# A change to a kernel

A Trainium2 kernel in raw Bass. Each change is traced through the code before it is run; then its result is given, and at the end why.

## The inputs

The reference program's inputs, by name, type and shape:

~~~text
dense_ctx: float32 [2048, 16]
ids: int32 [2048, 39]
tbl_0: float32 [1000, 32]
tbl_1: float32 [125000, 32]
tbl_2: float32 [12500, 32]
tbl_3: float32 [1250, 32]
tbl_4: float32 [1000, 32]
tbl_5: float32 [1250, 32]
tbl_6: float32 [125000, 32]
tbl_7: float32 [125000, 32]
tbl_8: float32 [1250, 32]
tbl_9: float32 [1250, 32]
tbl_10: float32 [1000, 32]
tbl_11: float32 [125000, 32]
tbl_12: float32 [1250, 32]
tbl_13: float32 [1000, 32]
tbl_14: float32 [125000, 32]
tbl_15: float32 [125000, 32]
tbl_16: float32 [1000, 32]
tbl_17: float32 [125000, 32]
tbl_18: float32 [1250, 32]
tbl_19: float32 [12500, 32]
tbl_20: float32 [1250, 32]
tbl_21: float32 [1250, 32]
tbl_22: float32 [1250, 32]
tbl_23: float32 [12500, 32]
tbl_24: float32 [12500, 32]
tbl_25: float32 [1250, 32]
tbl_26: float32 [1000, 32]
tbl_27: float32 [1250, 32]
tbl_28: float32 [1000, 32]
tbl_29: float32 [1000, 32]
tbl_30: float32 [12500, 32]
tbl_31: float32 [1250, 32]
tbl_32: float32 [12500, 32]
tbl_33: float32 [1250, 32]
tbl_34: float32 [1000, 32]
tbl_35: float32 [1000, 32]
tbl_36: float32 [1000, 32]
tbl_37: float32 [1250, 32]
tbl_38: float32 [1250, 32]
W_top1: float32 [208, 512]
b_top1: float32 [512]
W_top2: float32 [512, 256]
b_top2: float32 [256]
W_top3: float32 [256, 1]
L0_rec_W1: float32 [1521, 128]
L0_rec_W2: float32 [2496, 128]
~~~

## The kernel

This version passes the check below. Parts that the changes do not touch are left out, as marked.

~~~python
# ... lines 1 to 3 stand in the diff
F32 = mybir.dt.float32
BF16 = mybir.dt.bfloat16
I16 = mybir.dt.int16
I32 = mybir.dt.int32
ALU = mybir.AluOpType
ACT = mybir.ActivationFunctionType
P = 128
F = 39
D = 32
Q = 4
HID = 64
HALF_HID = HID // 2
FIN1 = 64
CONV2 = 128
B = 2048
TILES = B // P
CHUNKS = 2 * TILES
PAIRS = TILES // 2
PLACES = 32
HALF = PLACES // 2
SAMPLES = HALF * Q
SLICE = HALF * D
COLS = Q * SLICE
THIRDS = 3
ROWS = THIRDS * F
# ... lines 29 to 36 stand in the diff
F1A = -(-F // 4)
F1B = -(-TOP // 4)
F1 = F1A + F1B
GS = HID + F
GM = 2 * F
GROUPS = [3, 3, 2]
SPREAD = 2 * sum(GROUPS[:2])
DENSE = 16
PARTS = [slice(0, 19), slice(19, 32), slice(32, F)]
HOT = [26, 28, 29, 34, 35, 36]
N_HOT = len(HOT)
HOT_ROWS = 1000
HOT_P = 125
HOT_C = HOT_ROWS // HOT_P
HOT_TILES = TILES - 1
HOT_IDS = HOT_TILES * P
# ... lines 53 to 59 stand in the diff
ROTATION = [(0, 0, 0), (1, 2, 5), (4, 10, 12), (15, 19, 18)]
LEFT, = set(range(1, F // 2 + 1)) - {min((ROTATION[v][g] - ROTATION[u][g]) % F, (ROTATION[u][g] - ROTATION[v][g]) % F)
                                     for u, v in PRODUCTS if v < 4 for g in range(THIRDS)}
ROTATION.append((0, LEFT))
COPIES = len(ROTATION)
AGAIN = max(r for rs in ROTATION for r in rs)
XROWS = F + AGAIN
BANKS = 2
# ... lines 68 to 74 stand in the diff
SPILL_AT = [LOAD_ORDER[1], LOAD_ORDER[3], LOAD_ORDER[4]]
def hot_ids_of(n):
# ... lines 77 to 84 stand in the diff
        def sem(name):
            return ctx.enter_context(nc.semaphore(name))
        ids_tile = [sb(f"ids_tile{u}", [P, F], I32) for u in range(2)]
        emb = [sb(f"emb{u}", [P, F * D], F32) for u in range(NEMB)]
        turned = sb("turned", [P, 2, PLACES, GS], F32)
        gst = [turned[:, u] for u in range(2)]
        copies = sb("copies", [P, 2 * COPIES - 1, COLS], F32)
        x_copy = [[copies[0:ROWS, 4 * s + u if u < 4 else 8, :] for s in range(2 if u < 4 else 1)] for u in range(COPIES)]
        blocks = sb("blocks", [P, 2 * RING, SLICE], F32)
        xdiag = sb("xdiag", [P, HALF, GM], F32)
# ... lines 95 to 141 stand in the diff
                    for n, place in enumerate(HOT_PLACE)]
        hot_in = act2[0:N_HOT * TILES, 0, :].bitcast(I32)
        hot_narrow = act2[0:N_HOT * TILES, 1, :].bitcast(I16)[:, 0:P]
        hot_sum = act1[:, :, :].rearrange("p a b -> p (a b)")[:, 0:HOT_TILES * D].rearrange(
            "p (b t d) -> p b t d", b=HOT_BANKS, d=D)
        hidden = ctx.enter_context(nc.psum_tensor("hidden", [P, 2, BANKS, 512], F32))
        sums = ctx.enter_context(nc.psum_tensor("sums", [P, 4, 512], F32))
        gram = sums[:, 0:2, :]
        fin = sums[:, 2, :]
        misc = sums[:, 3, :]
        fin_conv2 = fin[:, 0:P]
        fin_final1 = fin[:, P:2 * P]
        outs2 = fin[:, 2 * P:4 * P].rearrange("p (m b) -> p m b", m=T2 // P)
# ... lines 155 to 161 stand in the diff
        hot_loaded = sem("hot_loaded")
        hot_index_loaded = [sem(f"hot_index_loaded{n}") for n in range(N_HOT)]
        hot_split = sem("hot_split")
        ones_ready = sem("ones_ready")
        hot_summed = sem("hot_summed")
        hot_copied = sem("hot_copied")
        hot_added = sem("hot_added")
# ... lines 169 to 186 stand in the diff
        copied = [[sem(f"copied{u}_{s}") for s in range(len(x_copy[u]))] for u in range(COPIES)]
        multiplied = sem("multiplied")
        hid_pairs = sem("hid_pairs")
# ... lines 190 to 198 left out
        l1_done = sem("l1_done")
        l1_act = sem("l1_act")
        l2_done = sem("l2_done")
# ... lines 202 to 215 stand in the diff
        SPILLS = 2 * len(PARTS) - 1
        N_GROUPS = len(GROUPS)
        PAIRS_A_CHUNK = STEPS * BANKS
        PAIRS_A_TILE = 2 * PAIRS_A_CHUNK
        GATHERS = F - N_HOT
# ... lines 221 to 224 left out
        def gram_places(k, chunk, j):
            n = GROUPS[j] * Q
            col = k % 2 * HALF * Q + 2 * sum(GROUPS[:j]) * Q + k // 2 * P
            group = hidden[:, j] if chunk == CHUNKS - 1 and j < 2 else gram
            return slice(col, col + 2 * n), group[:, :, 0:n * F].rearrange("p u (b i) -> p i u b", i=F)
        def late(chunk, j):
            return chunk == CHUNKS - 1 or chunk == CHUNKS - 2 and j == N_GROUPS - 1
        def gathers(tile, s):
            part = PARTS[s]
            each = len([f for f in range(part.start, part.stop) if f not in HOT])
            first = len([f for f in range(part.start, part.stop) if f not in HOT[:N_FIRST]])
            return each * (tile // 2 + 1) + (first - each if tile % 2 == 0 else 0)
        def loads_done(u, tile, k):
            return 16 * len(ROTATION[u]) * (tile + 1 if len(x_copy[u]) == 2 else 2 * tile + k + 1)
        @block.sync
# ... lines 240 to 282 stand in the diff
                             ).then_inc(ids_loaded[u], 16)
            def spill(p, u, some=range(len(PARTS))):
                tile = 2 * p + u
                if since(tile, 2) and 0 in some:
                    for v in range(COPIES):
                        for k in range(2):
                            if k or len(x_copy[v]) == 2:
# ... lines 290 to 297 stand in the diff
                            sp.wait_ge(placed, tile)
                        else:
                            sp.wait_ge(first_placed, N_FIRST)
                    if s == len(PARTS) - 1:
                        sp.wait_ge(spilled_first[u], 16 * 2 * (p + 1))
                        sp.dma_start(xt[u, F:F + AGAIN, :, :].rearrange("f h n -> (f h n)").rearrange("(a b) -> a b", a=16),
                                     xt[u, 0:AGAIN, :, :].rearrange("f h n -> (f h n)").rearrange("(a b) -> a b", a=16)
                                     ).then_inc(spilled[u], 16)
                    for h in range(2):
                        sp.dma_start(
                            xt[u, part, h, :].rearrange("f (s d) -> s f d", d=D),
                            emb[u][h::2, part.start * D:part.stop * D].rearrange("s (f d) -> s f d", d=D),
                        ).then_inc(spilled[u] if s else spilled_first[u], 16)
                if tile + 2 < TILES and len(PARTS) - 1 in some:
                    next_ids(p, u)
            def load_copies(p, u, k):
                chunk = 4 * p + 2 * u + k
# ... lines 315 to 321 stand in the diff
                        sp.wait_ge(multiplied, pairs_done(chunk - ahead, COPY_USES[v][-1], BANKS - 1))
                    elif v == 4:
                        sp.wait_ge(cleared, 3)
                    else:
                        sp.wait_ge(hot_summed, HOT_DONE[chunk])
# ... lines 327 to 342 stand in the diff
            def look_up(u, first=False, during=None):
                at = 0
                for f in range(F):
                    if f in (HOT[:N_FIRST] if first else HOT):
# ... lines 347 to 352 left out
                    s = [part.start <= f < part.stop for part in PARTS].index(True)
                    pool.indirect_dma_start(
                        out=emb[u][:, f * D:(f + 1) * D], out_offset=None, in_=tables[f],
                        in_offset=bass.IndirectOffsetOnAxis(ap=ids_tile[u][:, f:f + 1], axis=0),
                    ).then_inc(gathered[u][s], 16)
            for u in range(2):
                pool.wait_ge(ids_loaded[u], 16)
                look_up(u, u == 0)
            for p in range(PAIRS - 1):
                for u in range(2):
                    pool.wait_ge(ids_loaded[u], 16 * (p + 2))
# ... lines 364 to 367 left out
        def _(pe):
            halves = (slice(0, 64), slice(64, 128))
            def hidden_step(k, chunk, t):
                if t == 0 and since(chunk, 2):
                    pe.wait_ge(hid_turned, 2 * chunk - 2)
                for bank in range(BANKS):
                    pe.wait_ge(multiplied, pairs_done(chunk, t, bank))
                    for c in range(2):
                        at = 2 * ((PAIRS_A_CHUNK * k + BANKS * t + bank) % RING) + c
                        mm = nc.tensor.matmul(hidden[64 * c:64 * c + 64, k % 2, bank, :],
                                              w_pairs[0:ROWS, t, bank * HALF_HID:bank * HALF_HID + HID],
                                              blocks[0:ROWS, at, :], start=(t == 0), stop=(t == LAST))
                    mm.then_inc(hid_pairs, 1)
# ... lines 381 to 386 stand in the diff
                into = gram
                if chunk == CHUNKS - 1 and j < 2:
                    into = hidden[:, j]
# ... lines 390 to 394 left out
                for r in range(2 * GROUPS[j]):
                    place = 2 * sum(GROUPS[:j]) + r
                    for half in range(2):
                        rows = slice(64 * half, 64 * half + 64)
                        mm = nc.tensor.matmul(into[0:GS, half, r * GM:(r + 1) * GM],
                                              gst[k // 2][rows, 2 * place + k % 2, :],
                                              xdiag[rows, place, :], start=True, stop=True)
                mm.then_inc(gram_filled, 1)
            def final_sums(tile, u, j):
# ... lines 404 to 412 left out
                for n in range(n_all * j // 3, n_all * (j + 1) // 3):
                    if n < FH:
                        for c in halves:
                            mm = nc.tensor.matmul(fin_conv2[c, :], w_fin2[:, n, c], gram2[:, n, cols],
                                                  start=(n == 0), stop=(n == FH - 1))
                    else:
                        h = n - FH
                        c = h % 2
                        mm = nc.tensor.matmul(fin_final1[64 * c:64 * c + 64, :], w_fin1[:, h, :],
                                              gram1[:, h, cols], start=(h < 2), stop=(h >= F1 - 2))
                if j == 2:
                    mm.then_inc(fin_done, 1)
            def layer1(tile):
                pe.wait_ge(fin_out, 3 * (tile + 1))
                if since(tile, 1):
                    pe.wait_ge(y_copied, tile)
                for m in range(T1 // P):
                    for c in halves:
# ... lines 431 to 437 stand in the diff
                pe.wait_ge(l1_act, tile + 1)
                for m in range(T2 // P):
                    for c in range(T1 // P):
                        for h in halves:
                            mm = nc.tensor.matmul(outs2[h, m, :], wt2[:, c, m * P:(m + 1) * P][:, h], act1[:, c, :],
                                                  start=(c == 0), stop=(c == T1 // P - 1))
                mm.then_inc(l2_done, 1)
            def layer3(tile):
                pe.wait_ge(l2_act, tile + 1)
                for c in range(T2 // P):
                    for h in halves:
# ... lines 449 to 467 stand in the diff
                if n == 0:
                    pe.wait_ge(hot_split, 2)
                pe.wait_ge(ones_ready, HOT_C * (n + 1))
                banks = hot_banks(n)
                skip = hot_ids_of(n) - HOT_IDS
                for t in range(HOT_TILES):
                    for c in range(HOT_C):
                        mm = nc.tensor.matmul(banks[:, t // BANK_TILES, t % BANK_TILES],
                                              hot_ones[n][:, c, skip + t * P:skip + (t + 1) * P],
                                              upper[:, :, n, c, :], start=(c == 0), stop=(c == HOT_C - 1))
                for c in range(HOT_C if skip else 0):
                    for s in range(3):
# ... lines 480 to 497 stand in the diff
                    for t in range(STEPS):
                        hidden_step(k, chunk, t)
                        if t in (2, 4, 6):
# ... lines 501 to 509 left out
                        if not first:
                            tile = 2 * p - 2 + k // 2
                            if k % 2 == 0 and t == 4:
                                layer1(tile)
                            if k % 2 == 0 and t == 6:
                                layer2(tile)
# ... lines 516 to 522 stand in the diff
            gram_group(3, CHUNKS - 1, 1)
            layer1(TILES - 2)
            gram_group(3, CHUNKS - 1, 2)
            layer2(TILES - 2)
            layer3(TILES - 2)
            for j in range(3):
# ... lines 529 to 536 stand in the diff
                if since(chunk, 1):
                    act.wait_ge(hid_turned, 2 * chunk - 1)
                for bank in range(BANKS):
                    act.wait_ge(hid_pairs, pairs_done(chunk, LAST, bank))
                    for c in range(2):
                        q, other = 2 * c + bank, 2 * c + 1 - bank
                        op = nc.scalar.activation(hid_high[32 * q:32 * q + 32, :],
                                                  hidden[32 * other:32 * other + 32, k % 2, bank, :], ACT.Copy)
                op.then_inc(hid_sorted, 1)
                act.wait_ge(hid_sorted, 2 * chunk + 1)
                for q in (1, 3):
                    rows = slice(32 * q, 32 * q + 32)
                    op = nc.scalar.activation(hidden[rows, k % 2, 0, :], hidden[rows, k % 2, 1, :], ACT.Copy)
                op.then_inc(hid_sorted, 1)
            def place(tile):
                rows = emb[tile % 2][:, :].rearrange("p (f d) -> p f d", d=D)
                for n in range(N_HOT):
                    if n and HOT[n] == HOT[n - 1] + 1:
# ... lines 555 to 558 left out
            def spread_x(k, tile, chunk, part):
# ... lines 560 to 565 left out
                if since(chunk, 1):
                    act.wait_ge(gram_filled, N_GROUPS * (chunk - 1) + 2 + part)
                for q in range(Q):
                    rows = slice(32 * q, 32 * q + 32)
# ... lines 570 to 573 left out
            def gram_copy(k, tile, chunk, j):
# ... lines 575 to 585 left out
                for c in range(4):
                    rows = slice(c * SLOT, (c + 1) * SLOT)
                    copy(gram1[rows, 0:len(range(c, F, 4))], slice(c, F, 4), slice(HID, HID + SLOT))
                    rows = slice(c * SLOT, c * SLOT + TOP)
                    copy(gram1[rows, F1A:F1A + len(range(c, TOP, 4))], slice(SLOT + c, F, 4),
                         slice(HID + SLOT, GS), last_copy=(c == 3))
            def fin_half_copy(tile):
                act.wait_ge(fin_done, tile + 1)
                nc.scalar.activation(fin_half[:, :], fin_final1[64:128, :], ACT.Copy).then_inc(fin_half_out, 1)
# ... lines 595 to 604 left out
            def pair_body(p, first):
                for k in range(4):
                    chunk, tile, done = 4 * p + k, 2 * p + k // 2, 2 * p - 2 + k // 2
                    for t in range(STEPS):
                        if t == LAST:
                            sort_hidden(k, chunk)
                            if chunk == CHUNKS - 1:
                                fin_half_copy(TILES - 2)
# ... lines 613 to 623 left out
                            spread_x(k, tile, chunk, t // 2 - 2)
            act.dma_start(row_number[:, :], hot_rows).then_inc(hot_loaded, 16)
# ... lines 626 to 642 stand in the diff
                    nc.scalar.activation(emb[0][:, HOT[n] * D:(HOT[n] + 1) * D], first_rows(n), ACT.Copy).then_inc(first_placed, 1)
                if n:
                    act.wait_ge(hot_ready, n)
                nc.scalar.activation(hot_sum, hot_banks(n)[:, :, :, 2, :], ACT.Copy).then_inc(hot_copied, 1)
            act.wait_ge(hot_ready, N_HOT)
# ... lines 648 to 654 stand in the diff
            gram_copy(3, TILES - 1, CHUNKS - 1, 1)
            gram_copy(3, TILES - 1, CHUNKS - 1, 2)
            fin_half_copy(TILES - 1)
            relu1(TILES - 1)
            relu2(TILES - 1)
        @block.vector
        def _(dve):
            def turn_x(p, u):
                tile = 2 * p + u
                for s, part in enumerate(PARTS):
                    dve.wait_ge(gathered[u][s], 16 * gathers(tile, s))
                if tile:
                    dve.wait_ge(placed, tile)
                else:
                    dve.wait_ge(first_placed, N_FIRST)
                if since(tile, 2):
                    dve.wait_ge(gram_filled, 2 * N_GROUPS * (tile - 1))
                nc.vector.transpose(gst[u][:, :, HID:GS].rearrange("p r f -> p f r"),
                                    emb[u][:, :].rearrange("p (f d) -> p f d", d=D)).then_inc(xt_ready, 1)
            def two_slices(tile, bank):
                return tile[:, :].rearrange("p (c b n) -> p c b n", c=2, b=BANKS)[:, :, bank, :]
            def multiply(p, k, t):
                chunk = 4 * p + k
                u, v = PRODUCTS[t]
                for w in (u, v):
                    if COPY_USES[w][0] == t:
                        dve.wait_ge(copied[w][k % len(x_copy[w])], loads_done(w, 2 * p + k // 2, k % 2))
# ... lines 682 to 695 left out
            def copy_gram2(chunk, j):
# ... lines 697 to 699 left out
                nc.vector.tensor_copy(gram2[HID:P, 0:FH - 1, cols].rearrange("p h (u b) -> p h u b", u=2),
                                      g[0:HID, 1:F:2]).then_inc(gram2_out, 1)
# ... lines 702 to 706 left out
            def turn_hidden(k, chunk):
                for high in (1, 0):
# ... lines 709 to 711 left out
                    source = hid_high[:, :] if high else hidden[:, k % 2, 0, :]
                    nc.vector.transpose(gst[k // 2][:, k % 2::2, high * HALF_HID:high * HALF_HID + HALF_HID],
                                        source.rearrange("p (r d) -> p r d", d=D)).then_inc(hid_turned, 1)
            def final_copy(tile):
                dve.wait_ge(fin_half_out, tile + 1)
                nc.vector.tensor_tensor(z_rest[0:FIN1, :], fin_final1[0:FIN1, :], fin_half[:, :],
                                        ALU.add).then_inc(fin_out, 1)
                nc.vector.tensor_scalar(z_conv2[:, :], fin_conv2, 1.0, None, ALU.mult).then_inc(fin_out, 1)
                at = tile % 4 * 32
                nc.vector.tensor_scalar(z_rest[FIN1:FIN1 + DENSE, :], dense_rows[at:at + DENSE, tile // 4, :],
                                        1.0, None, ALU.mult).then_inc(fin_out, 1)
            def y_copy(tile):
# ... lines 724 to 736 stand in the diff
            dve.wait_ge(hot_split, 1)
            nc.vector.tensor_tensor(hot_table[:, 2], hot_table[:, 1], flat[:, 1], ALU.subtract).then_inc(hot_split, 1)
            def indices_to_ones(n):
                dve.wait_ge(hot_index_loaded[n], 16)
                for c in range(HOT_C):
                    nc.vector.tensor_scalar(hot_ones[n][:, c, :], hot_index[n], row_number[0:HOT_P, c:c + 1], None,
                                            ALU.is_equal).then_inc(ones_ready, 1)
            def add_parts(n):
                dve.wait_ge(hot_copied, n + 1)
                banks = hot_banks(n)
                nc.vector.tensor_tensor(hot_sum, banks[:, :, :, 1, :], hot_sum, ALU.add).then_inc(hot_added, 1)
# ... lines 748 to 785 stand in the diff
                for k in range(4):
                    done = 2 * p - 2 + k // 2
                    for t in range(STEPS):
                        if t == 0 and (k or not first):
                            turn_hidden((k - 1) % 4, 4 * p + k - 1)
                        of, step = (k, t + AHEAD) if t + AHEAD < STEPS else (k + 1, t + AHEAD - STEPS)
                        if step == 0 and of % 2 == 0 and not (last_pair and of == 4):
                            turn_x(p + of // 4, of // 2 % 2)
# ... lines 794 to 796 left out
                            final_copy(done)
                        if t == 3 and k % 2 and not first:
# ... lines 799 to 808 stand in the diff
            pair_body(PAIRS - 1, False, True)
            copy_gram2(CHUNKS - 2, N_GROUPS - 1)
            turn_hidden(3, CHUNKS - 1)
            final_copy(TILES - 2)
            copy_gram2(CHUNKS - 1, 0)
            copy_gram2(CHUNKS - 1, 1)
            relu(TILES - 2, l1_done, [outs1[:, m, :] for m in range(T1 // P)], bias1, act1, l1_act)
            copy_gram2(CHUNKS - 1, 2)
            relu(TILES - 2, l2_done, [outs2[:, m, :] for m in range(T2 // P)], bias2, act2, l2_act)
# ... lines 818 to 860 stand in the diff
~~~

## The check

Each version is built for the chip and then run in the instruction-level simulator with its race detector on. The run must end, and the outputs must be finite and agree with the reference within bounds. A version can fail by a data race, a semaphore race, a deadlock, NaN or inf, wrong values, a read of memory that it has not written, or a refusal by the build. The simulator fills memory that was never written with NaN and refuses most reads of bytes that still belong to an earlier tile.

## Change 1, to the kernel above

~~~diff
--- before.py
+++ after.py
@@ -1,3 +1,4 @@
+import itertools
 from contextlib import ExitStack
 import concourse.bass as bass
 from concourse import mybir
@@ -29,8 +30,6 @@
 PRODUCTS = [(0, 4), (0, 1), (0, 2), (1, 2), (0, 3), (1, 3), (2, 3)]
 STEPS = len(PRODUCTS)
 LAST = STEPS - 1
-W1T = -(-F * F // P)
-W1LAST = F * F - (W1T - 1) * P
 FH = -(-F // 2)
 SLOT = 32
 TOP = F - SLOT
@@ -53,7 +52,7 @@
 N_FIRST = 3
 BANK_TILES = 5
 HOT_BANKS = HOT_TILES // BANK_TILES
-HOT_PLACE = [0, 1, 0, 1, 2, 1][:N_HOT]
+HOT_PLACE = [0, 2, 1, 2, 1, 2][:N_HOT]
 HOT_DONE = [N_HOT - HOT_PLACE[::-1].index(u) for u in range(2)]
 T1 = 512
 T2 = 256
@@ -68,7 +67,6 @@
 PAIR = [(0, 2), (1, 3)]
 RING = 4
 AHEAD = 3
-SOONER = 4
 NEMB = 2
 COPY_USES = [[t for t, uv in enumerate(PRODUCTS) if u in uv] for u in range(COPIES)]
 LOAD_ORDER = sorted(range(COPIES), key=lambda u: COPY_USES[u][0])
@@ -77,8 +75,9 @@
     return B if n < N_FIRST else HOT_IDS
 def since(count, first):
     return count >= first
-def build(nc, dense, ids, hot_ids, hot_rows, tables, W_top1, b_top1, W_top2, b_top2, W_top3, W1, W2,
-          fold_c, to_columns_c, to_samples_c, xt, hot_t, y_out):
+N_FIN = FH * CONV2 + F1 * FIN1 + F1B * FIN1
+N_MLP = 2 * T1 + T1 // P * T2 + T1 // P + 2 * (T2 // P)
+def build(nc, dense, ids, hot_ids, hot_rows, tables, pairs, finals, layers, xt, hot_t, y_out):
     with ExitStack() as ctx:
         def sb(name, shape, dt):
             return ctx.enter_context(nc.sbuf_tensor(name, shape, dt))
@@ -95,47 +94,31 @@
         arena = sb("arena", [P, (FH + F1) * 2 * P], F32)
         gram2 = arena[:, 0:FH * 2 * P].rearrange("p (h b) -> p h b", h=FH)
         gram1 = arena[:, FH * 2 * P:].rearrange("p (h b) -> p h b", h=F1)
-        w_fin2 = sb("w_fin2", [P, FH, CONV2], F32)
-        w_fin1 = sb("w_fin1", [P, F1, FIN1], F32)
-        w_swapped = sb("w_swapped", [P, F1B, FIN1], F32)
+        weights = sb("weights", [P, N_FIN + N_MLP], F32)
+        ends = list(itertools.accumulate([0, FH * CONV2, F1 * FIN1, F1B * FIN1, T1, T1, T1 // P * T2, T1 // P, T2 // P, T2 // P]))
+        w_fin2, w_fin1, w_swapped, wt1a, wt1b, wt2, bias1, bias2, wt3 = [weights[:, a:b] for a, b in zip(ends, ends[1:])]
+        w_fin2 = w_fin2.rearrange("p (h n) -> p h n", h=FH)
+        w_fin1 = w_fin1.rearrange("p (h n) -> p h n", h=F1)
+        w_swapped = w_swapped.rearrange("p (h n) -> p h n", h=F1B)
+        wt2 = wt2.rearrange("p (m n) -> p m n", m=T1 // P)
         w_pairs = sb("w_pairs", [P, STEPS, HID + HALF_HID], F32)
         hid_high = sb("hid_high", [P, 512], F32)
-        to_columns = sb("to_columns", [P, P], F32)
-        to_samples = sb("to_samples", [P, P], F32)
         fin_half = sb("fin_half", [FIN1, P], F32)
         z_conv2 = sb("z_conv2", [P, P], F32)
         z_rest = sb("z_rest", [FIN1 + DENSE, P], F32)
         dense_rows = sb("dense_rows", [P, TILES // 4, P], F32)
-        wt1a = sb("wt1a", [CONV2, T1], F32)
-        wt1b = sb("wt1b", [FIN1 + DENSE, T1], F32)
-        wt2 = sb("wt2", [P, T1 // P, T2], F32)
         act1 = sb("act1", [P, T1 // P, P], F32)
         act2 = sb("act2", [P, T2 // P, P], F32)
-        dense_in = hid_high[:, 0:TILES * DENSE].rearrange("p (t c) -> p t c", t=TILES)
-        wt3 = sb("wt3", [P, T2 // P], F32)
-        bias1 = sb("bias1", [P, T1 // P], F32)
-        bias2 = sb("bias2", [P, T2 // P], F32)
         y_col = sb("y_col", [P, TILES], F32)
-        y_row = sb("y_row", [TILES, P], F32)
         looked_up = sb("looked_up", [P, HOT_TILES, N_HOT, D], F32)
         row_number = sb("row_number", [P, HOT_C], F32)
-        n_fold = W1T * STEPS * P // 2
-        n_w1p = W1T * 3 * HID // 2
-        fold = arena[:, 0:n_fold].bitcast(BF16).rearrange("p (t c) -> p t c", t=W1T)
-        w1_parts = arena[:, n_fold:n_fold + n_w1p].bitcast(BF16).rearrange("p (s t k) -> p s t k", s=3, t=W1T)
-        o = n_fold + n_w1p
-        w1_in = arena[:, o:o + W1T * HID].rearrange("p (t k) -> p t k", t=W1T)
-        w1_rem = arena[:, o + W1T * HID:o + 2 * W1T * HID].rearrange("p (t k) -> p t k", t=W1T)
-        o_end = o + 2 * W1T * HID
+        w_mirrored = xdiag[:, :, :].rearrange("p a b -> p (a b)")[0:ROWS, 0:STEPS * (HID + HALF_HID)].rearrange("p (t k) -> p t k", t=STEPS)
         part = N_HOT * HOT_C * D
-        words = turned[:, :, :, :].rearrange("p u r f -> p (u r f)")
-        hot_table = words[0:HOT_P, 0:3 * part].rearrange("p (s n) -> p s n", s=3)
-        upper = words[0:HOT_P, 0:3 * part].bitcast(BF16).rearrange("p (s n c d h) -> p s n c d h", s=3, n=N_HOT, c=HOT_C, h=2)
+        hot_table = weights[0:HOT_P, 0:3 * part].rearrange("p (s n) -> p s n", s=3)
+        upper = weights[0:HOT_P, 0:3 * part].bitcast(BF16).rearrange("p (s n c d h) -> p s n c d h", s=3, n=N_HOT, c=HOT_C, h=2)
         upper = upper[:, :, :, :, :, 1]
         some = blocks[:, :, :].rearrange("p a b -> p (a b)").bitcast(I16)
-        rest = words[:, 3 * part:].bitcast(I16)
-        hot_index = [(some[0:HOT_P, n * B:n * B + hot_ids_of(n)] if n < 4 else
-                      rest[0:HOT_P, (n - 4) * HOT_IDS:(n - 3) * HOT_IDS]) for n in range(N_HOT)]
+        hot_index = [some[0:HOT_P, n % 4 * B:n % 4 * B + hot_ids_of(n)] for n in range(N_HOT)]
         ones_places = [copies[0:HOT_P, 0:4, :].rearrange("p a b -> p (a b)"),
                        copies[0:HOT_P, 4:8, :].rearrange("p a b -> p (a b)"), arena[0:HOT_P, :]]
         hot_ones = [ones_places[place].bitcast(BF16)[:, 0:HOT_C * hot_ids_of(n)].rearrange("p (c n) -> p c n", c=HOT_C)
@@ -155,7 +138,6 @@
         outs1 = misc[:, :].rearrange("p (m b) -> p m b", m=T1 // P)
         ids_loaded = [sem(f"ids_loaded{u}") for u in range(2)]
         gathered = [[sem(f"gathered{u}_{s}") for s in range(len(PARTS))] for u in range(NEMB)]
-        consts_loaded = sem("consts_loaded")
         hot_in_loaded = sem("hot_in_loaded")
         hot_cast = sem("hot_cast")
         hot_stored = sem("hot_stored")
@@ -169,18 +151,13 @@
         hot_ready = sem("hot_ready")
         placed = sem("placed")
         first_placed = sem("first_placed")
-        fold_loaded = sem("fold_loaded")
         w1_loaded = sem("w1_loaded")
         fin_loaded = sem("fin_loaded")
         fin_weights = sem("fin_weights")
         mlp_loaded = sem("mlp_loaded")
-        zeroed = sem("zeroed")
-        w1_split = sem("w1_split")
-        w_folded = sem("w_folded")
         w_ready = sem("w_ready")
+        dense_loaded = sem("dense_loaded")
         cleared = sem("cleared")
-        dense_turned = sem("dense_turned")
-        dense_ready = sem("dense_ready")
         xt_ready = sem("xt_ready")
         spilled_first = [sem(f"spilled_first{u}") for u in range(2)]
         spilled = [sem(f"spilled{u}") for u in range(2)]
@@ -202,14 +179,12 @@
         l2_act = sem("l2_act")
         y_done = sem("y_done")
         y_copied = sem("y_copied")
-        y_turned = sem("y_turned")
-        y_ready = sem("y_ready")
         stored = sem("stored")
         def hot_banks(n):
-            place = hidden[:, :, :, :].rearrange("p u b c -> p (u b) c") if n % 2 else sums
+            place = hidden[:, :, :, :].rearrange("p u b c -> p (u b) c") if n % 2 == 0 else sums
             return place[:, 0:HOT_BANKS, 0:BANK_TILES * 3 * D].rearrange("p b (t s d) -> p b t s d", s=3, d=D)
         def first_rows(n):
-            place = hidden[:, 1, 0, :] if n % 2 else sums[:, HOT_BANKS - 1, :]
+            place = hidden[:, 1, 0, :] if n % 2 == 0 else sums[:, HOT_BANKS - 1, :]
             return place[:, BANK_TILES * 3 * D:BANK_TILES * 3 * D + D]
         ids_t = ids.rearrange("(t p) f -> t p f", p=P)
         block = ctx.enter_context(nc.Block())
@@ -240,43 +215,17 @@
         def _(sp):
             sp.dma_start(ids_tile[0][:, :], ids_t[0]).then_inc(ids_loaded[0], 16)
             sp.dma_start(hot_in, hot_ids.rearrange("n (t p) -> (n t) p", p=P)).then_inc(hot_in_loaded, 16)
-            sp.wait_ge(zeroed, 1)
+            sp.dma_start(w_pairs[0:ROWS, :, :], pairs[0]).then_inc(w1_loaded, 16)
+            sp.dma_start(w_mirrored, pairs[1]).then_inc(w1_loaded, 16)
             sp.wait_ge(hot_cast, 1)
             sp.dma_start(hot_t.rearrange("n (t p) -> (n t) p", p=P), hot_narrow).then_inc(hot_stored, 16)
             sp.wait_ge(hot_stored, 16)
             for n in range(N_HOT):
+                if n >= 4:
+                    sp.wait_ge(ones_ready, HOT_C * (n - 3))
                 sp.dma_start(hot_index[n], hot_t[n, B - hot_ids_of(n):].partition_broadcast(HOT_P)).then_inc(hot_index_loaded[n], 16)
-                if n == 0:
-                    w1_hid = W1[0:(W1T - 1) * P, 0:HID].rearrange("(t p) k -> p t k", p=P)
-                    sp.dma_start(w1_in[:, 0:W1T - 1, :], w1_hid).then_inc(w1_loaded, 16)
-                    sp.dma_start(w1_in[0:W1LAST, W1T - 1, :], W1[(W1T - 1) * P:F * F, 0:HID]).then_inc(w1_loaded, 16)
-            sp.dma_start(ids_tile[1][:, :], ids_t[1]).then_inc(ids_loaded[1], 16)
-            def load_w2():
-                sp.wait_ge(zeroed, 4)
-                sp.dma_start(w_fin2[:, 0:FH - 1, :],
-                             W2[0:(FH - 1) * P, :].rearrange("(h p) n -> p h n", p=P)).then_inc(fin_loaded, 16)
-                sp.dma_start(w_fin2[0:HID, FH - 1, :], W2[(FH - 1) * P:F * HID, :]).then_inc(fin_loaded, 16)
-            def load_weights():
-                w1_fin = W1[:, HID:HID + FIN1].rearrange("(i j) k -> j i k", j=F)
-                for c in range(4):
-                    rows = slice(c * SLOT, (c + 1) * SLOT)
-                    top = slice(c * SLOT, c * SLOT + TOP)
-                    n = len(range(c, F, 4))
-                    n_top = len(range(c, TOP, 4))
-                    sp.dma_start(w_fin1[rows, 0:n, :], w1_fin[0:SLOT, c::4, :]).then_inc(fin_loaded, 16)
-                    sp.dma_start(w_fin1[top, F1A:F1A + n_top, :],
-                                 w1_fin[SLOT:F, SLOT + c::4, :]).then_inc(fin_loaded, 16)
-                    sp.dma_start(w_swapped[rows, 0:n_top, :],
-                                 w1_fin[SLOT + c::4, 0:SLOT, :].rearrange("i j k -> j i k")).then_inc(fin_loaded, 16)
-                with nc.allow_non_contiguous_dma(reason="a few hundred words"):
-                    sp.dma_start(wt3[:, :], W_top3.rearrange("(m p) n -> p (m n)", p=P)).then_inc(mlp_loaded, 16)
-                    sp.dma_start(bias1[:, :], b_top1.rearrange("(m p) -> p m", p=P)).then_inc(mlp_loaded, 16)
-                    sp.dma_start(bias2[:, :], b_top2.rearrange("(m p) -> p m", p=P)).then_inc(mlp_loaded, 16)
-                sp.dma_start(wt1a[:, :], W_top1[FIN1:FIN1 + CONV2, :]).then_inc(mlp_loaded, 16)
-                sp.dma_start(wt1b[0:FIN1, :], W_top1[0:FIN1, :]).then_inc(mlp_loaded, 16)
-                sp.dma_start(wt1b[FIN1:FIN1 + DENSE, :],
-                             W_top1[FIN1 + CONV2:FIN1 + CONV2 + DENSE, :]).then_inc(mlp_loaded, 16)
-                sp.dma_start(wt2[:, :, :], W_top2.rearrange("(m p) n -> p m n", p=P)).then_inc(mlp_loaded, 16)
+                if n == 3:
+                    sp.dma_start(ids_tile[1][:, :], ids_t[1]).then_inc(ids_loaded[1], 16)
             def next_ids(p, u):
                 sp.wait_ge(gathered[u][len(PARTS) - 1], 16 * gathers(2 * p + u, len(PARTS) - 1))
                 sp.dma_start(ids_tile[u][:, :], ids_t[bass.ds(2 * p + 2 + u, 1)].rearrange("o p f -> (o p) f")
@@ -290,8 +239,6 @@
                                 sp.wait_ge(copied[v][k % len(x_copy[v])], loads_done(v, tile - 2, k))
                 for s in some:
                     part = PARTS[s]
-                    if s == 1 and tile == 0:
-                        load_w2()
                     sp.wait_ge(gathered[u][s], 16 * gathers(tile, s))
                     if s == 1:
                         if tile:
@@ -315,7 +262,7 @@
                 if k == 0:
                     sp.wait_ge(spilled[u], 16 * SPILLS * (p + 1))
                 for v in LOAD_ORDER:
-                    if v in SPILL_AT and k == 1 and SOONER <= chunk // 2 + 1 < TILES:
+                    if v in SPILL_AT and k == 1 and chunk // 2 + 1 < TILES and (chunk > 1 or v != SPILL_AT[-1]):
                         spill((chunk // 2 + 1) // 2, 1 - u, [SPILL_AT.index(v)])
                     ahead = len(x_copy[v])
                     if since(chunk, ahead):
@@ -327,16 +274,21 @@
                     for g, r in enumerate(ROTATION[v]):
                         sp.dma_start(x_copy[v][k % ahead][g::THIRDS, :],
                                      xt[u, r:r + F, k, :]).then_inc(copied[v][k % ahead], 16)
+                if chunk == 1:
+                    spill(0, 1, [len(PARTS) - 1])
             for tile in range(TILES):
                 p, u = tile // 2, tile % 2
-                if tile < SOONER:
+                if tile == 0:
                     spill(p, u)
                 load_copies(p, u, 0)
                 if tile == 1:
-                    load_weights()
+                    sp.wait_ge(hot_summed, N_HOT)
+                    sp.dma_start(weights[:, 0:N_FIN], finals).then_inc(fin_loaded, 16)
                 load_copies(p, u, 1)
-            sp.wait_ge(y_ready, 1)
-            sp.dma_start(y_out.rearrange("(t p) c -> t (p c)", p=P), y_row[:, :]).then_inc(stored, 16)
+                if tile == 1:
+                    sp.dma_start(weights[:, N_FIN:], layers).then_inc(mlp_loaded, 16)
+            sp.wait_ge(y_copied, TILES)
+            sp.dma_start(y_out, y_col[:, :]).then_inc(stored, 16)
             sp.wait_ge(stored, 16)
         @block.gpsimd
         def _(pool):
@@ -381,6 +333,8 @@
             def gram_group(k, chunk, j):
                 if j == 0:
                     pe.wait_ge(hid_turned, 2 * chunk + 2)
+                    if chunk == 0:
+                        pe.wait_ge(hot_ready, N_HOT)
                 if j in (0, 2):
                     pe.wait_ge(xdiag_ready, 2 * chunk + 1 + j // 2)
                 group = N_GROUPS * chunk + j
@@ -431,7 +385,7 @@
                         nc.tensor.matmul(outs1[c, m, :], wt1a[:, m * P:(m + 1) * P][:, c], z_conv2[:, :],
                                          start=True, stop=False)
                     for c in halves:
-                        mm = nc.tensor.matmul(outs1[c, m, :], wt1b[:, m * P:(m + 1) * P][:, c], z_rest[:, :],
+                        mm = nc.tensor.matmul(outs1[c, m, :], wt1b[0:FIN1 + DENSE, m * P:(m + 1) * P][:, c], z_rest[:, :],
                                               start=False, stop=True)
                 mm.then_inc(l1_done, 1)
             def layer2(tile):
@@ -449,19 +403,7 @@
                         mm = nc.tensor.matmul(misc[h, 0:1], act2[:, c, h], wt3[:, c:c + 1],
                                               start=(c == 0), stop=(c == T2 // P - 1))
                 mm.then_inc(y_done, 1)
-            def fold_weights():
-                pe.wait_ge(w1_split, 5)
-                pe.wait_ge(fold_loaded, 16)
-                for m in range(STEPS):
-                    for s in range(3):
-                        for r in range(W1T):
-                            mm = nc.tensor.matmul(misc[:, m * HID:(m + 1) * HID], fold[:, r, m * P:(m + 1) * P],
-                                                  w1_parts[:, s, r, :], start=(s == 0 and r == 0),
-                                                  stop=(s == 2 and r == W1T - 1))
-                mm.then_inc(w_folded, 1)
             def look_up(n):
-                if n == 1:
-                    pe.wait_ge(dense_ready, 1)
                 if n >= 2:
                     pe.wait_ge(hot_ready, n - 1)
                     pe.wait_ge(first_placed, min(n - 1, N_FIRST))
@@ -480,18 +422,11 @@
                         mm = nc.tensor.matmul(first_rows(n), hot_ones[n][:, c, 0:P], upper[:, s, n, c, :],
                                               start=(c == 0 and s == 0), stop=(c == HOT_C - 1 and s == 2))
                 mm.then_inc(hot_summed, 1)
-            pe.wait_ge(consts_loaded, 48)
-            for t in range(TILES):
-                mm = nc.tensor.matmul(hidden[0:DENSE, t // 8, t // 4 % 2, (t % 4) * P:(t % 4 + 1) * P],
-                                      dense_in[:, t, :], to_columns[:, :], start=True, stop=True)
-            mm.then_inc(dense_turned, 1)
             for n in range(N_HOT):
-                if n == 3:
-                    fold_weights()
                 look_up(n)
-            pe.wait_ge(hot_ready, N_HOT)
+            pe.wait_ge(hot_ready, N_HOT - 1)
             pe.wait_ge(first_placed, N_FIRST)
-            pe.wait_ge(w_ready, 2)
+            pe.wait_ge(w_ready, 1)
             def pair_body(p, first):
                 for k in range(4):
                     chunk = 4 * p + k
@@ -516,7 +451,7 @@
                             if k % 2 and t == 2:
                                 layer3(tile)
             pair_body(0, True)
-            pe.wait_ge(mlp_loaded, 16 * 7)
+            pe.wait_ge(mlp_loaded, 16)
             for p in range(1, PAIRS):
                 pair_body(p, False)
             gram_group(3, CHUNKS - 1, 0)
@@ -529,8 +464,6 @@
                 final_sums(TILES - 1, 1, j)
             for layer in (layer1, layer2, layer3):
                 layer(TILES - 1)
-            pe.wait_ge(y_copied, TILES)
-            nc.tensor.matmul(fin[0:TILES, 0:P], y_col[:, :], to_samples[:, :], start=True, stop=True).then_inc(y_turned, 1)
         @block.scalar
         def _(act):
             def sort_hidden(k, chunk):
@@ -626,17 +559,7 @@
             for n, f in enumerate(HOT):
                 act.dma_start(hot_table[:, 0, n * HOT_C * D:(n + 1) * HOT_C * D],
                               tables[f].rearrange("(p c) d -> p (c d)", c=HOT_C)).then_inc(hot_loaded, 16)
-            act.dma_start(to_columns[:, :], to_columns_c).then_inc(consts_loaded, 16)
-            act.dma_start(to_samples[:, :], to_samples_c).then_inc(consts_loaded, 16)
-            act.dma_start(dense_in, dense.rearrange("(t p) c -> p t c", p=P)).then_inc(consts_loaded, 16)
-            act.wait_ge(hot_index_loaded[1], 16)
-            act.dma_start(fold, fold_c).then_inc(fold_loaded, 16)
-            act.wait_ge(dense_turned, 1)
-            for c in range(4):
-                op = nc.scalar.activation(
-                    dense_rows[32 * c:32 * c + DENSE, :, :].rearrange("p (a b) n -> p a b n", a=2),
-                    hidden[0:DENSE, :, :, c * P:(c + 1) * P], ACT.Copy)
-            op.then_inc(dense_ready, 1)
+            act.dma_start(dense_rows[:, :, :], dense).then_inc(dense_loaded, 16)
             for n in range(N_HOT):
                 act.wait_ge(hot_summed, n + 1)
                 if n < N_FIRST:
@@ -648,7 +571,7 @@
             place(1)
             act.wait_ge(cleared, 3)
             pair_body(0, True)
-            act.wait_ge(mlp_loaded, 16 * 7)
+            act.wait_ge(mlp_loaded, 16)
             for p in range(1, PAIRS):
                 pair_body(p, False)
             gram_copy(3, TILES - 1, CHUNKS - 1, 0)
@@ -724,13 +647,13 @@
                 dve.wait_ge(y_done, tile + 1)
                 nc.vector.tensor_scalar(y_col[:, bass.ds(tile, 1)], misc[:, 0:1], 1.0, None,
                                         ALU.mult).then_inc(y_copied, 1)
-            nc.vector.memset(w1_in[96:P, W1T - 1, :], 0.0).then_inc(zeroed, 1)
-            nc.vector.memset(w_fin2[:, FH - 1, :], 0.0).then_inc(zeroed, 1)
-            nc.vector.memset(w_fin1[:, :, :], 0.0).then_inc(zeroed, 1)
-            nc.vector.memset(w_swapped[:, :, :], 0.0).then_inc(zeroed, 1)
+            nc.vector.memset(arena[:, (FH - 1) * 2 * P:], 0.0).then_inc(cleared, 1)
             dve.wait_ge(hot_in_loaded, 16)
             nc.vector.tensor_copy(hot_narrow, hot_in).then_inc(hot_cast, 1)
-            nc.vector.memset(arena[:, o_end:], 0.0).then_inc(cleared, 1)
+            nc.vector.memset(x_copy[4][0], 0.0).then_inc(cleared, 1)
+            dve.wait_ge(w1_loaded, 32)
+            nc.vector.tensor_tensor(w_pairs[0:ROWS, :, :], w_pairs[0:ROWS, :, :], w_mirrored, ALU.add).then_inc(w_ready, 1)
+            nc.vector.memset(xdiag[:, :, :], 0.0).then_inc(cleared, 1)
             dve.wait_ge(hot_loaded, 16 * (N_HOT + 1))
             flat = upper.rearrange("p s n c d -> p s (n c d)")
             nc.vector.tensor_tensor(hot_table[:, 1], hot_table[:, 0], flat[:, 0], ALU.subtract).then_inc(hot_split, 1)
@@ -748,38 +671,14 @@
                 dve.wait_ge(hot_added, n + 1)
                 nc.vector.tensor_tensor(looked_up[:, :, n, :].rearrange("p (b t) d -> p b t d", b=HOT_BANKS),
                                         banks[:, :, :, 0, :], hot_sum, ALU.add).then_inc(hot_ready, 1)
-            indices_to_ones(0)
-            dve.wait_ge(w1_loaded, 32)
-            nc.vector.tensor_copy(w1_parts[:, 0], w1_in).then_inc(w1_split, 1)
-            dve.wait_ge(w1_split, 1)
-            nc.vector.tensor_tensor(w1_rem, w1_in, w1_parts[:, 0], ALU.subtract).then_inc(w1_split, 1)
-            dve.wait_ge(w1_split, 2)
-            nc.vector.tensor_copy(w1_parts[:, 1], w1_rem).then_inc(w1_split, 1)
-            dve.wait_ge(w1_split, 3)
-            nc.vector.tensor_tensor(w1_in, w1_rem, w1_parts[:, 1], ALU.subtract).then_inc(w1_split, 1)
-            dve.wait_ge(w1_split, 4)
-            nc.vector.tensor_copy(w1_parts[:, 2], w1_in).then_inc(w1_split, 1)
-            indices_to_ones(1)
-            nc.vector.memset(xdiag[:, :, :], 0.0).then_inc(cleared, 1)
-            nc.vector.memset(x_copy[4][0], 0.0).then_inc(cleared, 1)
-            dve.wait_ge(hot_summed, 1)
-            indices_to_ones(2)
-            add_parts(0)
-            dve.wait_ge(hot_summed, 2)
-            indices_to_ones(3)
-            add_parts(1)
-            dve.wait_ge(w_folded, 1)
-            folded = misc[:, 0:STEPS * HID].rearrange("p (m k) -> p m k", k=HID)
-            nc.vector.tensor_copy(w_pairs[:, :, 0:HID], folded).then_inc(w_ready, 1)
-            nc.vector.tensor_copy(w_pairs[:, :, HID:], folded[:, :, 0:HALF_HID]).then_inc(w_ready, 1)
-            indices_to_ones(4)
-            add_parts(2)
-            dve.wait_ge(hot_summed, 4)
-            indices_to_ones(5)
+            for n in range(3):
+                indices_to_ones(n)
             for n in range(3, N_HOT):
-                add_parts(n)
+                add_parts(n - 3)
+                dve.wait_ge(hot_summed, n - 1)
+                indices_to_ones(n)
             def add_swapped():
-                dve.wait_ge(fin_loaded, 16 * 14)
+                dve.wait_ge(fin_loaded, 16)
                 nc.vector.tensor_tensor(w_fin1[:, F1A - F1B:F1A, :], w_fin1[:, F1A - F1B:F1A, :], w_swapped[:, :, :],
                                         ALU.add).then_inc(fin_weights, 1)
             def pair_body(p, first, last_pair):
@@ -799,10 +698,15 @@
                             y_copy(done)
                         if t == 0 and k == 3 and first:
                             add_swapped()
+            turn_x(0, 0)
             dve.wait_ge(ones_ready, HOT_C * N_HOT)
-            turn_x(0, 0)
+            for n in range(N_HOT - 3, N_HOT - 1):
+                add_parts(n)
             for t in range(AHEAD):
                 multiply(0, 0, t)
+                if t == 1:
+                    add_parts(N_HOT - 1)
+            dve.wait_ge(dense_loaded, 16)
             pair_body(0, True, False)
             for p in range(1, PAIRS - 1):
                 pair_body(p, False, False)
@@ -818,43 +722,59 @@
             y_copy(TILES - 2)
             final_copy(TILES - 1)
             y_copy(TILES - 1)
-            dve.wait_ge(y_turned, 1)
-            nc.vector.tensor_copy(y_row[:, :], fin[0:TILES, 0:P]).then_inc(y_ready, 1)
-def constants():
+def layouts(W1, W2, W_top1, b_top1, W_top2, b_top2, W_top3, dense):
     import numpy as np
-    fold = np.zeros((W1T * P, STEPS * P), "bfloat16")
-    def pair(i, j, column):
-        fold[i * F + j, column] = fold[j * F + i, column] = 1
+    order = [32 * (2 * h + q) + 2 * (2 * sum(GROUPS[:j]) + r) + k for k in range(2) for j in range(len(GROUPS))
+             for h in range(2) for r in range(2 * GROUPS[j]) for q in range(2)]
+    numbers = np.full((P, HOT_C), -1, "float32")
+    numbers[0:HOT_P] = np.arange(HOT_ROWS).reshape(HOT_P, HOT_C)
+    w1 = W1.reshape(F, F, HID + FIN1)
+    pairs = np.zeros((2, ROWS, STEPS, HID + HALF_HID), "float32")
     for t, (u, v) in enumerate(PRODUCTS):
         for g in range(min(len(ROTATION[u]), len(ROTATION[v]))):
             for i in range(F):
-                pair((i + ROTATION[u][g]) % F, (i + ROTATION[v][g]) % F, t * P + THIRDS * i + g)
-    fold = np.ascontiguousarray(fold.reshape(W1T, P, STEPS * P).transpose(1, 0, 2))
-    order = [32 * (2 * h + q) + 2 * (2 * sum(GROUPS[:j]) + r) + k for k in range(2) for j in range(len(GROUPS))
-             for h in range(2) for r in range(2 * GROUPS[j]) for q in range(2)]
-    to_columns = np.eye(P, dtype="float32")[:, order]
-    numbers = np.full((P, HOT_C), -1, "float32")
-    numbers[0:HOT_P] = np.arange(HOT_ROWS).reshape(HOT_P, HOT_C)
-    return fold, to_columns, np.ascontiguousarray(to_columns.T), numbers
+                a, b = (i + ROTATION[u][g]) % F, (i + ROTATION[v][g]) % F
+                for side, row in enumerate([w1[a, b], w1[b, a]][0:1 if a == b else 2]):
+                    pairs[side, THIRDS * i + g, t, 0:HID] = row[0:HID]
+                    pairs[side, THIRDS * i + g, t, HID:] = row[0:HALF_HID]
+    fin2 = np.zeros((FH, P, CONV2), "float32")
+    fin2.reshape(FH * P, CONV2)[0:F * HID] = W2
+    fin1 = np.zeros((P, F1, FIN1), "float32")
+    swapped = np.zeros((P, F1B, FIN1), "float32")
+    w1_fin = w1[:, :, HID:]
+    for c in range(4):
+        n, n_top = len(range(c, F, 4)), len(range(c, TOP, 4))
+        fin1[c * SLOT:(c + 1) * SLOT, 0:n] = w1_fin[c::4, 0:SLOT].transpose(1, 0, 2)
+        fin1[c * SLOT:c * SLOT + TOP, F1A:F1A + n_top] = w1_fin[SLOT + c::4, SLOT:F].transpose(1, 0, 2)
+        swapped[c * SLOT:(c + 1) * SLOT, 0:n_top] = w1_fin[0:SLOT, SLOT + c::4]
+    finals = np.concatenate([fin2.transpose(1, 0, 2).reshape(P, -1), fin1.reshape(P, -1), swapped.reshape(P, -1)], 1)
+    top1 = np.zeros((2, P, T1), "float32")
+    top1[0] = W_top1[FIN1:FIN1 + CONV2]
+    top1[1, 0:FIN1] = W_top1[0:FIN1]
+    top1[1, FIN1:FIN1 + DENSE] = W_top1[FIN1 + CONV2:]
+    layers = np.concatenate([top1[0], top1[1], W_top2.reshape(T1 // P, P, T2).transpose(1, 0, 2).reshape(P, -1),
+                             b_top1.reshape(-1, P).T, b_top2.reshape(-1, P).T, W_top3.reshape(-1, P).T], 1)
+    rows = np.zeros((4, SLOT, TILES // 4, P), "float32")
+    rows[:, 0:DENSE] = dense.reshape(TILES // 4, 4, P, DENSE)[:, :, order].transpose(1, 3, 0, 2)
+    return order, {"hot_rows": numbers, "pairs": pairs, "finals": np.ascontiguousarray(finals),
+                   "layers": np.ascontiguousarray(layers), "dense_rows": rows.reshape(P, TILES // 4, P)}
 def kernel(**inputs):
     import numpy as np
     import concourse.bacc as bacc
     from concourse.bass_utils import run_bass_kernel_spmd
     nc = bacc.Bacc("TRN2", target_bir_lowering=False, num_devices=1)
-    fold, to_columns, to_samples, numbers = constants()
-    arrays = {n: np.ascontiguousarray(inputs[n]) for n in
-              ["dense_ctx", "ids", *[f"tbl_{f}" for f in range(F)], "W_top1", "b_top1", "W_top2", "b_top2",
-               "W_top3", "L0_rec_W1", "L0_rec_W2"]}
-    arrays |= {"fold": fold, "to_columns": to_columns, "to_samples": to_samples, "hot_rows": numbers,
-               "hot_ids": np.ascontiguousarray(inputs["ids"][:, HOT].T)}
+    order, arrays = layouts(*[np.asarray(inputs[n]) for n in ["L0_rec_W1", "L0_rec_W2", "W_top1", "b_top1", "W_top2", "b_top2", "W_top3", "dense_ctx"]])
+    arrays |= {n: np.ascontiguousarray(inputs[n]) for n in ["ids", *[f"tbl_{f}" for f in range(F)]]}
+    arrays["hot_ids"] = np.ascontiguousarray(inputs["ids"][:, HOT].T)
     arrays = {f"in_{n}": a for n, a in arrays.items()}
     d = {n: nc.dram_tensor(n, a.shape, mybir.dt.from_np(a.dtype), kind="ExternalInput").ap()
          for n, a in arrays.items()}
-    y = nc.dram_tensor("out_y", (B, 1), F32, kind="ExternalOutput").ap()
+    y = nc.dram_tensor("out_y", (P, TILES), F32, kind="ExternalOutput").ap()
     xt = nc.dram_tensor("xt", (2, XROWS, 2, SAMPLES * D), F32, kind="Internal").ap()
     hot_t = nc.dram_tensor("hot_t", (N_HOT, B), I16, kind="Internal").ap()
-    build(nc, d["in_dense_ctx"], d["in_ids"], d["in_hot_ids"], d["in_hot_rows"], [d[f"in_tbl_{f}"] for f in range(F)], d["in_W_top1"], d["in_b_top1"],
-          d["in_W_top2"], d["in_b_top2"], d["in_W_top3"], d["in_L0_rec_W1"], d["in_L0_rec_W2"],
-          d["in_fold"], d["in_to_columns"], d["in_to_samples"], xt, hot_t, y)
+    build(nc, d["in_dense_rows"], d["in_ids"], d["in_hot_ids"], d["in_hot_rows"], [d[f"in_tbl_{f}"] for f in range(F)],
+          d["in_pairs"], d["in_finals"], d["in_layers"], xt, hot_t, y)
     r = run_bass_kernel_spmd(nc, [arrays], core_ids=[0])
-    return r.results[0]["out_y"]
+    out = np.empty((TILES, P), "float32")
+    out[:, order] = np.asarray(r.results[0]["out_y"]).T
+    return out.reshape(B, 1)
~~~

### Trace

1. Hunks in order.
 - Imports `itertools`. Drops `W1T`, `W1LAST`, `SOONER`. `HOT_PLACE` becomes [0,2,1,2,1,2].
 - `build` takes `pairs`, `finals`, `layers`; `N_FIN`, `N_MLP` are new.
 - One `weights` tile replaces nine. `to_columns`, `to_samples`, `y_row` and the fold views go. `w_mirrored` lies in `xdiag`, `hot_table` in `weights`, `hot_index` in four slots of `blocks`.
 - Semaphores: several dropped, `dense_loaded` added. `hot_banks` and `first_rows` swap parity.
 - SP: weights loaded by four DMAs, `ones_ready` wait, spill order of tiles 1 to 3, y store.
 - PE: no dense transpose, fold or y transpose; `hot_ready` waits moved.
 - ACT: one dense load. DVE: memsets, pair sum, order of the hot look-ups.
 - Host: layouts and the output permutation.

2. Sizes. FH=20, F1A=10, F1B=2, F1=12. `N_FIN` = 2560+768+128 = 3456. `N_MLP` = 1024+1024+4+4 = 2056. `weights` has 5512 words, the sum of the nine old tiles. `ends` gives 0, 2560, 3328, 3456, 3968, 4480, 5504, 5508, 5510, 5512, and the host order (fin2, fin1, swapped; top1[0], top1[1], W_top2, b1, b2, W_top3) matches. Total SBUF shrinks.

3. Does `hot_table` outlive its place? 3*part = 3*1536 = 4608 words, reaching past `N_FIN` into the layer weights. `finals` is issued after `sp.wait_ge(hot_summed, N_HOT)`, and `layers` comes later on SP. `hot_summed` 6 means every matmul reading `upper` is complete; the DVE splits came before `hot_split` 2, on which PE waited. Both loads are ordered.

4. Index slots. `blocks` is 8*512 words = 8192 I16 = 4*2048, so four slots fit exactly. n=4 reuses slot 0 after `ones_ready` 8, n=5 reuses slot 1 after 16; those are the completions of `indices_to_ones(0)` and `(1)`. `multiply` first writes `blocks` after `ones_ready` 48. No overlap in time.

5. Ones places. Place 2 (`arena`) serves n=1,3,5; place 1 serves n=2,4; place 0 serves n=0. DVE waits `hot_summed` n-1: 2 before n=3, 3 before n=4, 4 before n=5, so each previous reader is finished. `HOT_DONE` becomes [1,5]: x_copy set 0 after look-up 0, set 1 after look-up 4. Both correct.

6. Does `arena` keep NaN where gram views are never copied? `memset(arena[:, 4864:])` covers gram2's last block and all of gram1, on 128 partitions. n=1 then writes 8*2048 bf16 = 8192 words on partitions 0 to 124, leaving ones and zeros, finite as fp32. Partitions 125 to 127 stay zero. `fin2` and `fin1` are zero there, so finite times zero is zero. The memset and n=1's write are both on DVE, a strict FIFO, and `hot_cast`, `hot_stored` and `hot_index_loaded` lie between them: the cast follows the memset in the queue.

7. `w_mirrored`: 7*96 = 672 of `xdiag`'s 1248 words, 117 partitions. DVE waits `w1_loaded` 32, the total of both DMAs, before the sum. The next instruction is `memset(xdiag)`, over bytes the sum reads. Can the write pass the read? The Trainium skill's VectorE page says a next op does not start until the pipeline empties, and warns that this does not make a read-after-write visible. Here it is a write after read, so the inputs are already consumed. PE waits `w_ready` 1 and reads only `0:ROWS`, all of which is loaded. ACT and the x_copy[4] load wait `cleared` 3: arena, x_copy[4], xdiag are exactly three.

8. Look-up chain. DVE makes ones 0,1,2. Iteration 3: `add_parts(0)`, `hot_summed` 2, ones 3. Iteration 4: `add_parts(1)`, `hot_summed` 3. Iteration 5: `add_parts(2)`, `hot_summed` 4, whose look-up 3 needs `hot_ready` 2, already given. `turn_x(0, 0)` needs `first_placed` 3, from `hot_summed` 3. Parts 3 and 4 follow, then multiply 0 and 1, then part 5. Multiplies 0 and 1 need only chunk 0's copies of 0, 4, 1, which SP loads after `hot_summed` 1 and `cleared` 3. Every wait has an earlier source.

9. PSUM. Even n use `hidden` and odd use `sums`, so n=4 is last in `hidden` and n=5 last in `sums`. PE enters `hidden_step` after `hot_ready` 5, when ACT and DVE have both read n=4. Part 5 is read from `sums` banks 0 to 2 while PE writes `hidden`: different banks. The first write of `gram` waits `hot_ready` 6 in `gram_group` for chunk 0. The n=2 `first_rows` read in `hidden[:,1,0]` runs beside DVE on `sums`, and PE returns there for n=4 only after `hot_ready` 3 and `first_placed` 3.

10. Could SP block on `placed`? In chunk 1, `SPILL_AT` = [4,2,3]. v=0 waits `hot_summed` 5; v=4 spills part 0; v=2 spills part 1, which waits `placed` 1. ACT's `place(1)` needs `hot_ready` 6, which needs only chunk 0's copies. Part 2 is spilled after the loop and also calls `next_ids(0, 1)`. `spilled[1]` gains 2+2+1 = 5 increments of 16, equal to `SPILLS`, before chunk 2 waits 80.

11. Chunk 3 now spills tile 2: `spill(1, 0, ...)`. Its `copied` waits are for tile 0, e.g. 64 on `copied[4][0]`. Chunk 2's load there was issued only after chunk 1's multiply, which waited for 64, so no later increment stands in. The part 1 spill waits `placed` 2 ahead of chunk 3's load of copy 2. The ACT lines that call `place(2)` are left out. At chunk 7 SP already had this order for tile 4, so in a non-first pair body the placing must precede the fourth chunk's sort; whether `first` alters it is not printed. `layers` follows chunk 3, and PE and ACT need it only after pair 0.

12. Counts. `fin_loaded` 16 and `mlp_loaded` 16 each match one DMA. `add_swapped` at k=3, t=0 needs `finals`, issued before chunk 3's loads. `dense_loaded` 16 has one load, waited before `pair_body`; the y store waits `y_copied` 16, every column of `y_col`.

13. Values. The old fold summed W1[ij] and W1[ji], once if equal; the host puts one in each side and leaves side 1 zero if a == b. Rows with g=2 of step 0 have zero weights over the zeroed x_copy[4]. fin1, its top block and swapped keep the old [j, i], [j, i] and [i, j] orders. Dense rows sit at 32*(tile%4)+c, tile//4, columns permuted by `order`, as `final_copy` reads. Old `y_row[t, order[k]] = y_col[k, t]` equals `out[:, order] = y.T`. `wt1b[0:80]` matches `z_rest`'s 80 rows.

14. Nothing followed to a failure. The riskiest new access is the reuse of `weights` under the hot table, closed by `sp.wait_ge(hot_summed, N_HOT)`; the riskiest order is the earlier spill of tile 2, partly resting on unprinted ACT lines. Next is the `xdiag` memset behind the pair sum, closed by DVE order. The forecast is a pass, with a small share left for a hang or a race.

Verdict before the run: it passes the check (chance of passing: 83 in 100).

### Result

The version failed with a data race.

~~~text
RaceCondition: Single-core race (core 0)
WRITE(xdiag) without proper synchronization with prior op READ(xdiag) which is DVE instruction #4, but this WRITE is only synchronized with DVE instructions through #0.
Prior Instruction I-9708 : DVE TensorTensor wait:S[w1_loaded]>=32 out=[dt.float32@w_pairs_set:[[672, 117], [1, 672]]] in=[dt.float32@w_pairs_set:[[672, 117], [1, 672]], dt.float32@xdiag_set:[[1248, 117], [1, 672]]] op=AluOpType.add  update:S[w_ready]++1
Current Instruction I-9709 : DVE Memset out=[dt.float32@xdiag_set:[[1248, 128], [1, 1248]]] mode=Const constant=0  update:S[cleared]++1
~~~

## Trying a fix

The message names two DVE instructions: the pair sum, DVE instruction #4, reads 672 words of `xdiag` on 117 partitions through `w_mirrored`, and `memset(xdiag)` then writes all 1248 words on 128 partitions. The write is synchronized with DVE only through #0, so no wait covers the sum. The change laid `w_mirrored` in `xdiag` and put the memset directly behind its reader. Step 7 saw this pair but took queue order as enough; the check wants a completion. A repair must make the memset wait for the sum's own increment, `w_ready` 1. Moving the memset alone supplies no wait. The early arena memset needs none: its later DVE writer follows `hot_cast`, `hot_stored` and `hot_index_loaded`, a chain starting behind that memset.

~~~diff
--- before.py
+++ after.py
@@ -654,4 +654,5 @@
             dve.wait_ge(w1_loaded, 32)
             nc.vector.tensor_tensor(w_pairs[0:ROWS, :, :], w_pairs[0:ROWS, :, :], w_mirrored, ALU.add).then_inc(w_ready, 1)
+            dve.wait_ge(w_ready, 1)
             nc.vector.memset(xdiag[:, :, :], 0.0).then_inc(cleared, 1)
             dve.wait_ge(hot_loaded, 16 * (N_HOT + 1))
~~~

With the wait, the memset starts only after the pair sum has signalled completion, which closes the reported read and write. `w_ready` is raised once, by that earlier DVE instruction, so the wait cannot deadlock, and neither counts nor space change. The remaining risk is a second fault hidden by this one, chiefly the earlier spill of tile 2 against ACT lines left out; the other reused places traced so far are ordered by waits. Chance of passing: 86 in 100.

The patched version passed the check.

The pass confirms that waiting on `w_ready` orders the pair sum before the `xdiag` memset; the patched version was not run on a chip. The patch cures the fault and gives up only the overlap of those two instructions. "Moving the memset alone supplies no wait" is too wide: behind the printed `dve.wait_ge(hot_split, 1)` it would follow a wait on a later DVE instruction's completion. For the same reason "A repair must make the memset wait for the sum's own increment" is too strict.

## Why change 1 failed

The deciding rule shows in the message: a write after a read of the same bytes by two VectorE instructions needs a wait that covers the read or an explicit drain between them, and queue order does not count. Before the change `xdiag` had no reader ahead of its memset, so no wait was needed there.

Harm on a chip is unclear. The Trainium skill's VectorE page describes a DRAIN between ops, but also says that an instruction that is not held starts earlier. By its model this memset is not held: it has no inputs, and its output starts in the sum's output quadrant. The page's measured stale data are for read-after-write, which does not decide a write behind a read.

The trace in hindsight. Step 7 went wrong. It found the exact pair and asked "Can the write pass the read?", then closed it with "the inputs are already consumed". That leaned on the DRAIN sentence, left out the page's qualification that an instruction not held starts earlier, and took the measured hazard to be the only one.

The printed code showed the gap: `w_ready` is incremented by the sum and, in the printed lines, waited on only by PE, and no DVE wait on a DVE completion stands between the sum and the memset.

Step 6 also rests on a weak reason, "strict FIFO". What orders the `arena` memset before look-up 1's ones is the chain that it names beside this: `hot_cast`, SP's wait, `hot_stored`, `hot_index_loaded[1]`, on which DVE waits. The patched version passed with that chain unchanged. Step 14 named the `xdiag` memset and repeated "closed by DVE order".

To carry over. When scratch data is placed in a buffer that the same VectorE queue then overwrites, look between the read and the write for an explicit drain of that engine, or for a wait on the reader's own completion semaphore or on that of a later compute instruction of the queue, direct or through a chain of waits on other engines or DMAs; this checker does not accept that queue's order for a write after a read.
